# A change to a kernel

A Trainium2 kernel in raw Bass. Each change is traced through the code before it is run; then its result is given, and at the end why.

## The inputs

From the reference program:

~~~python
kernel_name = 'mk_xattn_ffn_d2_seqx_r8_b64c0d'
~~~

The reference program's inputs, by name, type and shape:

~~~text
x: float32 [16, 128, 256]
fside_S2_0: float32 [128]
ctx_2048: float32 [16, 128, 256]
L0_xattn_k: float32 [16, 256]
L0_ffn_W: float32 [256, 256]
L0_ffn_bias: float32 [256]
L0_ffn_rw1: float32 [64, 256]
L0_ffn_rb1: float32 [64]
L0_ffn_rw2: float32 [32, 64]
L0_ffn_rb2: float32 [32]
L0_ffn_A: float32 [16, 16, 256]
L0_ffn_B: float32 [16, 256, 16]
L0_ffn_gates: float32 [16]
L1_xattn_wq: float32 [256, 256]
L1_xattn_bq: float32 [256]
L1_xattn_wkv: float32 [512, 256]
L1_xattn_bkv: float32 [512]
L1_xattn_wp: float32 [256, 256]
L1_xattn_bp: float32 [256]
L1_ffn_router_w: float32 [32, 256]
L1_ffn_expert_bias: float32 [32]
L1_ffn_gate_w: float32 [32, 128, 256]
L1_ffn_up_w: float32 [32, 128, 256]
L1_ffn_down_w: float32 [32, 256, 128]
L1_ffn_shared_gate_w: float32 [128, 256]
L1_ffn_shared_up_w: float32 [128, 256]
L1_ffn_shared_down_w: float32 [256, 128]
~~~

## The kernel

This version passes the check below. Parts that the changes do not touch are left out, as marked.

~~~python
from contextlib import ExitStack
import numpy as np
import concourse.bass as bass
from concourse import mybir
F32 = mybir.dt.float32
BF16 = mybir.dt.bfloat16
U32 = mybir.dt.uint32
ALU = mybir.AluOpType
ACT = mybir.ActivationFunctionType
AX = mybir.AxisListType
NB = 16
NE = 32
GB = 4
MAGIC = 12582912.0
PACK = [("ident", 128), ("par", 2), ("cols", 4), ("rw1", 128), ("rw2", 16),
        ("W", 512), ("A", 512), ("B", 512), ("wk", 512), ("wv", 512), ("rw", 64)]
# ... lines 17 to 22 left out
ROWS = [("skip", 128), ("bias", 256), ("rb2", 16), ("gates", 16), ("bq", 256), ("bv", 256), ("bp", 256), ("eb", 32), ("iota", 32)]
# ... lines 24 to 29 left out
class Engine:
    def __init__(self, sem):
        self.sem, self.count, self.queue, self.seen = sem, 0, [], {}
    def _waits(self, waits):
        for w in waits:
            if w is None:
                continue
            if isinstance(w, list):
                self._waits(w)
                continue
            sem, val = w
            if self.seen.get(id(sem), 0) < val:
                self.seen[id(sem)] = val
                self.queue.append(lambda e, s=sem, v=val: e.wait_ge(s, v))
    def __call__(self, fn, *waits, inc=True):
        self._waits(waits)
        if not inc:
            self.queue.append(fn)
            return None
        self.count += 1
        self.queue.append(lambda e: fn(e).then_inc(self.sem, 1))
        return (self.sem, self.count)
    def dma(self, sem, out, in_, *waits):
        self._waits(waits)
        sem[1] += 16
        self.queue.append(lambda e: e.dma_start(out, in_).then_inc(sem[0], 16))
        return (sem[0], sem[1])
    def run(self, e):
# ... lines 58 to 73 stand in the diff
        def sb(name, shape, dt=F32):
            return ctx.enter_context(nc.sbuf_tensor(name, shape, dt))
        def sem(name):
            return ctx.enter_context(nc.semaphore(name))
# ... lines 78 to 81 left out
        PE, DVE, AC, PO, SP = (Engine(sem(n)) for n in ("s_pe", "s_dve", "s_act", "s_pool", "s_sp"))
        xs = sb("xs", [128, NB, 256])
        cT = sb("cT", [128, 2, NB, 128])
# ... lines 85 to 93 left out
        ident = P("ident")
        psum = Ring([ctx.enter_context(nc.psum_tensor(f"ps{i}", [128, 512], F32)) for i in range(6)])
        psO = Ring([ctx.enter_context(nc.psum_tensor(f"po{i}", [128, 512], F32)) for i in range(2)])
# ... lines 97 to 100 left out
        t_x, t_cT = [None] * 4, [None] * 4
        def load_group(g):
            s = slice(GB * g, GB * g + GB)
            t_x[g] = SP.dma(d_x[g], xs[:, s, :], xv[:, s, :])
# ... lines 105 to 114 left out
        half = sb("half", [128, NE])
# ... lines 116 to 124 left out
        c_idb = DVE(lambda e: e.tensor_copy(idb[:, :], ident), t_pk)
        cols = P("cols")
        c_nrb = DVE(lambda e: e.tensor_scalar(nrb1[:, :], cols[0:64, 1:2], -1.0, None, ALU.mult))
        c_bk = [DVE(lambda e, c=c: e.tensor_scalar(bkm[:, c, :], P("par"), cols[:, 2 + c:3 + c], None, ALU.mult))
                for c in range(2)]
# ... lines 130 to 149 stand in the diff
            return pi, p, t
# ... lines 151 to 154 left out
        wtb = big[:, 1, 1536:1792].bitcast(BF16)
# ... lines 156 to 165 stand in the diff
            t = DVE(lambda e: e.reciprocal(wsm[:, 4:6], wsm[:, 2:4]), t)
            tt = []
            for c in range(2):
                s = slice(256 * c, 256 * c + 256)
                u = DVE(lambda e, wv=wv, c=c, s=s: e.tensor_scalar(wtmp[:, s], wv[:, c, :], wsm[:, 4 + c:5 + c], MAGIC,
                                                                ALU.mult, ALU.add), t)
                u = DVE(lambda e, s=s: e.tensor_scalar(wtb[:, s], wtmp[:, s], -MAGIC, None, ALU.add), u)
                u = DVE(lambda e, c=c: e.tensor_scalar(wdg[:, c, :], ident, wsm[:, 2 + c:3 + c], None, ALU.mult), t)
# ... lines 174 to 215 stand in the diff
                for c in range(2):
                    m = 128 * c + 64 * hh
                    i0 = vT[:, m:m + 64].rearrange("p (h i) -> p h i", h=8).unsqueeze(3).broadcast_to((128, 8, 8, 8))
                    i1 = cT[:, c, b, 64 * hh:64 * hh + 64].rearrange("p (h j) -> p h j", h=8).unsqueeze(2)\
                        .broadcast_to((128, 8, 8, 8))
                    o = kv[:, c, b % GB, :].rearrange("p (h i j) -> p h i j", h=8, i=8)
                    t = PO(lambda e, o=o, i0=i0, i1=i1: e.tensor_tensor(o, i0, i1, ALU.mult), te, wk, t_cT[g])
# ... lines 223 to 238 stand in the diff
                                                 s[:, c, :].unsqueeze(2).broadcast_to((128, 16, 8)), ALU.mult), t)
            s_r.done(si, t2)
            T["u", b] = (ui, u, t2)
# ... lines 242 to 250 stand in the diff
                po = p[:, :].rearrange("p (b h c) -> p b h c", b=GB, h=2)[:, :, h2, :]
                parts = [(0, 0)] if co == 0 else [(0, 1), (1, 0)]
                for n, (ci, d) in enumerate(parts):
                    last = h2 == 1 and n == len(parts) - 1
# ... lines 255 to 265 stand in the diff
            psum.done(pi, t)
            t = DVE(lambda e: e.tensor_reduce(AT[:, co, :, 16 * hp:16 * hp + 16].rearrange("p b (h j) -> p b h j", h=2),
                                              z[:, :].rearrange("p (b h i j) -> p b h j i", b=GB, h=2, i=8),
                                              AX.X, ALU.add), t, wa)
            z_r.done(zi, t)
            T["ATt", g] = t
        def A4(b):
            g = b // GB
            ai, AT, _ = T["AT", g]
            ui, u, tu = T["u", b]
# ... lines 276 to 283 stand in the diff
        xT_r = ring("xT", [128, 256], 4)
        hb_r = ring("hb", [64, 3, 128], 3)
        lg_r = ring("lg", [128, 80], 4)
        ix_r = ring("ix", [128, 8], 3, U32)
# ... lines 288 to 331 stand in the diff
            t = DVE(lambda e: e.tensor_scalar(c2, R("iota")[:, 0:16], ixf[:, 0:1], s[:, 0:1], ALU.is_equal, ALU.mult),
                    t, ti)
            t2 = DVE(lambda e: e.tensor_scalar(co, R("iota")[:, 0:16], ixf[:, 1:2], s[:, 1:2], ALU.is_equal, ALU.mult))
            t = DVE(lambda e: e.tensor_tensor(co, co, c2, ALU.add), t, t2)
            T["co", b] = (li, co, t)
# ... lines 337 to 363 stand in the diff
                   w, te, inc=False)
            for c in range(2):
                t = PE(lambda e, c=c: e.matmul(p[:, 0:256], wxT[:, 128 * c:128 * c + 128],
                                               P("B")[:, 256 * c:256 * c + 256], start=False, stop=(c == 1)),
# ... lines 368 to 373 stand in the diff
        xi_r = ring("xi", [128, 256], 2)
        xib_r = ring("xib", [128, 256], 2, BF16)
        xiT_r = ring("xiT", [128, 256], 2, BF16)
        q_r = ring("q", [128, 256], 2)
        qT_r = ring("qT", [128, 256], 3)
        kz_r = ring("kz", [128, 2, 2, 128], 3)
        v_r = ring("v", [128, 256], 3)
        sm_r = ring("sm", [128, 64], 4)
        P_r = ring("P", [128, 512], 3)
        PT_r = ring("PT", [128, 512], 3)
        o_r = ring("o", [128, 256], 2)
        def quantized(src, t, sc):
# ... lines 386 to 408 stand in the diff
            xiT_r.done(k, t)
# ... lines 410 to 422 stand in the diff
                                                            bias=bkm[:, o, m:m + 1], scale=P("par")[:, m:m + 1]),
# ... lines 424 to 453 stand in the diff
        def C2(b):
            ki, kz, tk_ = T["kz", b]
            vi, v, tv = T["v", b]
# ... lines 457 to 510 stand in the diff
                    t, tpv, w)
            psO.done(oi, t)
            T["o", b] = (i, o, t)
# ... lines 514 to 523 stand in the diff
            sm_r.done(si, t)
            t = DVE(lambda e: e.tensor_tensor(xs[:, b, :], xs[:, b, :], wt[:, :], ALU.add), t, T["xc", b])
            w_r.done(wi, t)
            T["xC", b] = t
        x4 = tk[:, :, :].rearrange("p h n -> p (h n)").rearrange("p (c b t) -> p c b t", c=2, b=NB)
# ... lines 529 to 544 stand in the diff
        sc, sb_, ra, rb, rc = (big[:, 0, 512 * i:512 * i + 512] for i in range(5))
        sc, sb_ = (v.rearrange("p (b e) -> p b e", e=NE) for v in (sc, sb_))
        m8 = sb("m8", [128, NB, 8])
        i8 = sb("i8", [128, NB, 8], U32)
        f8 = sb("f8", [128, NB, 8])
# ... lines 550 to 562 stand in the diff
            t = DVE(lambda e: e.reciprocal(B_, B_), t)
            t = DVE(lambda e: e.tensor_tensor(C_, C_, B_, ALU.mult), t, tl)
# ... lines 565 to 574 stand in the diff
                t1 = DVE(lambda e, b=b: e.max(m8[:, b, :], sb_[:, b, :]), t)
                t2 = DVE(lambda e, b=b: e.max_index(i8[:, b, :], m8[:, b, :], sb_[:, b, :]), t1)
            t = DVE(lambda e: e.tensor_copy(f8[:, :, :], i8[:, :, :]), t2)
            io = R("iota").unsqueeze(1).broadcast_to((128, NB, NE))
            A3_, B3_ = (v.rearrange("p (b e) -> p b e", e=NE) for v in (A_, B_))
            for k in range(4):
                o = A3_ if k == 0 else B3_
                t = DVE(lambda e, k=k, o=o: e.tensor_tensor(o, io, f8[:, :, k:k + 1].broadcast_to((128, NB, NE)),
                                                          ALU.is_equal), t)
                if k:
                    t = DVE(lambda e: e.tensor_tensor(A_, A_, B_, ALU.add), t)
            t = DVE(lambda e: e.tensor_tensor(A_, A_, S, ALU.mult), t)
            t = DVE(lambda e: e.tensor_reduce(den[:, 0, :], A3_, AX.X, ALU.add), t)
            t = DVE(lambda e: e.tensor_scalar(den[:, 0, :], den[:, 0, :], 1e-20, None, ALU.add), t)
            t = DVE(lambda e: e.reciprocal(den[:, 1, :], den[:, 0, :]), t)
            t = DVE(lambda e: e.tensor_tensor(pr[:, :, :], A3_, den[:, 1, :].unsqueeze(2).broadcast_to((128, NB, NE)),
                                              ALU.mult), t)
# ... lines 592 to 605 stand in the diff
                                                                 h[:, 128 * k:128 * k + 128], wd[:, :],
                                                                 start=True, stop=True), th, w, inc=(s == 1))
                    if q == 1:
                        hh_r.done(hi, t)
                    tl = []
# ... lines 611 to 685 stand in the diff
            o = cut[0]
            cut[0] += n
            return flat[:, 2560 + o:2560 + o + n]
# ... lines 689 to 702 stand in the diff
            to = SP.dma(d_out, ov[:, GB * g:GB * g + GB, :], xs[:, GB * g:GB * g + GB, :],
                        [T["acc", b] for b in range(GB * g, GB * g + GB)])
# ... lines 705 to 707 left out
        block.scalar(AC.run)
        block.gpsimd(PO.run)
        block.vector(DVE.run)
        block.tensor(PE.run)
def kernel(**inputs):
    import concourse.bacc as bacc
    from concourse.bass_utils import run_bass_kernel_spmd
    I = {k: np.asarray(v) for k, v in inputs.items()}
# ... lines 716 to 723 left out
    put("ident", np.eye(128, dtype=f))
# ... lines 725 to 734 left out
    put("wk", halves(I["L1_xattn_wkv"][:256].T))
    put("wv", halves(I["L1_xattn_wkv"][256:].T))
# ... lines 737 to 750 left out
    down = np.concatenate([I["L1_ffn_down_w"], I["L1_ffn_shared_down_w"][None]])
    gu = np.ascontiguousarray(np.concatenate([up(gate), up(upw)], 3))
    wd = np.ascontiguousarray(down.transpose(0, 2, 1))
    arrays = {"in_x": np.ascontiguousarray(I["x"]), "in_ctxT": ctxT, "in_tk": tk,
              "in_pack": pack, "in_qp": qp, "in_rows": rows, "in_gu": gu, "in_wd": wd}
    nc = bacc.Bacc("TRN2", target_bir_lowering=False, num_devices=1)
    args = [nc.dram_tensor(n, v.shape, mybir.dt.from_np(v.dtype), kind="ExternalInput").ap() for n, v in arrays.items()]
    args.append(nc.dram_tensor("out_0", (16, 128, 256), F32, kind="ExternalOutput").ap())
# ... lines 759 to 761 left out
~~~

## The check

Each version is built for the chip and then run in the instruction-level simulator with its race detector on. The run must end, and the outputs must be finite and agree with the reference within bounds. A version can fail by a data race, a semaphore race, a deadlock, NaN or inf, wrong values, a read of memory that it has not written, or a refusal by the build. The simulator fills memory that was never written with NaN and refuses most reads of bytes that still belong to an earlier tile.

## Change 1, to the kernel above

~~~diff
--- before.py
+++ after.py
@@ -58,16 +58,18 @@
         for fn in self.queue:
             fn(e)
 class Ring:
-    def __init__(self, slots):
-        self.slots, self.last, self.n = slots, [[] for _ in slots], 0
+    def __init__(self, slots, last=()):
+        self.slots = slots
+        self.free = [(i, list(last)) for i in range(len(slots))]
     def take(self):
-        i = self.n % len(self.slots)
-        self.n += 1
-        w, self.last[i] = self.last[i], None
-        assert w is not None
+        i, w = self.free.pop(0)
         return i, self.slots[i], w
+    def get(self):
+        while not self.free:
+            yield
+        return self.take()
     def done(self, i, *toks):
-        self.last[i] = list(toks)
+        self.free.append((i, list(toks)))
 def build(nc, a_x, a_ctxT, a_tk, a_pack, a_qp, a_rows, a_gu, a_wd, out):
     ctx = ExitStack()
     with ctx:
@@ -130,20 +132,22 @@
         c_lgb = DVE(lambda e: e.tensor_tensor(lgb[:, :], R("rb2"), R("gates"), ALU.add), t_rows)
         small = ring("small", [128, 16], 8)
         def norm(b, src_ready, out_ring):
-            si, st, w = small.take()
+            si, st, w = yield from small.get()
             stats = st[:, 0:6]
             mv = st[:, 6:8]
             rstd = st[:, 8:9]
             t = DVE(lambda e: e.bn_stats(stats, xs[:, b, :]), src_ready, w)
             t = DVE(lambda e: e.bn_aggr(mv, stats), t)
+            yield
             t = PO(lambda e: e.tensor_tensor(st[:, 9:10], mv[:, 1:2], epsc[:, :], ALU.add), t, c_eps)
             t = PO(lambda e: e.tensor_tensor(rstd, st[:, 9:10], nhalf[:, :], ALU.pow), t, c_nh)
-            i, o, w = out_ring.take()
+            i, o, w = yield from out_ring.get()
+            yield
             t = DVE(lambda e: e.tensor_scalar(o[:, :], xs[:, b, :], mv[:, 0:1], rstd, ALU.subtract, ALU.mult), t, w)
             small.done(si, t)
             return i, o, t
         def transposed(src, t_src):
-            pi, p, w = psum.take()
+            pi, p, w = yield from psum.get()
             for c in range(2):
                 t = PE(lambda e, c=c: e.transpose(p[:, 128 * c:128 * c + 128], src[:, 128 * c:128 * c + 128], ident),
                        t_src, w, t_pk, inc=(c == 1))
@@ -156,10 +160,12 @@
         wsm = sb("wsm", [128, 8])
         wdg = big[:, 1, 1792:2048].rearrange("p (c n) -> p c n", c=2)
         t_wint = []
+        yield
         t_qp = SP.dma(dsem("d_qp"), big[:, 1, 0:1024], a_qp)
         last = None
         for n in range(2):
             wv = big[:, 1, 512 * n:512 * n + 512].rearrange("p (c i) -> p c i", c=2)
+            yield
             t = DVE(lambda e, wv=wv: e.tensor_reduce(wsm[:, 0:2], wv, AX.X, ALU.max, apply_absolute_value=True),
                     t_qp, last)
             t = DVE(lambda e: e.tensor_scalar(wsm[:, 2:4], wsm[:, 0:2], 1.0 / 127.0, 1e-8, ALU.mult, ALU.max), t)
@@ -174,42 +180,60 @@
                 tt.append(u)
             pi, p, w = psum.take()
             pb = p[:, :].bitcast(BF16)
+            yield
             for c in range(2):
                 for k in range(2):
                     o = 256 * k + 128 * c
                     u = PE(lambda e, o=o, c=c, k=k, pb=pb: e.transpose(pb[:, o:o + 128],
                            wtb[:, 256 * c + 128 * k:256 * c + 128 * k + 128], idb[:, :]), w, tt, c_idb)
+            yield
             u2 = DVE(lambda e, n=n, pb=pb: e.tensor_copy(wint[:, n, :, :].rearrange("p a b -> p (a b)"), pb[:, 0:512]), u)
             psum.done(pi, u2)
             pi, p, w = psum.take()
+            yield
             for c in range(2):
                 u = PE(lambda e, c=c, p=p: e.matmul(p[:, 128 * c:128 * c + 128], ones[:, :], wdg[:, c, :],
                                                start=True, stop=True), w, tt, c_ones)
+            yield
             u3 = DVE(lambda e, n=n, p=p: e.tensor_copy(swb[:, n, :], p[:, 0:256]), u)
             psum.done(pi, u3)
             last = [u, u2, u3]
             t_wint.append([u2, u3])
         T = {}
+        jobs = []
+        def spawn(job):
+            jobs.append(job)
+        def need(*key):
+            while key not in T:
+                yield
+        def run_jobs():
+            while jobs:
+                for job in list(jobs):
+                    try:
+                        next(job)
+                    except StopIteration:
+                        jobs.remove(job)
         xn_r = ring("xn", [128, 256], 3)
         vT_r = ring("vT", [128, 256], 9)
         kv_r = Ring([big[:, i, :].rearrange("p (c b n) -> p c b n", c=2, b=GB) for i in range(2)])
-        kv_r.last[1] = list(t_wint[0]) + list(t_wint[1])
+        kv_r.free[1] = (1, t_wint[0] + t_wint[1])
         z_r = ring("z", [128, 512], 3)
         AT_r = ring("AT", [128, 2, GB, 128], 2)
         u_r = ring("u", [128, 2, 128], 6)
         s_r = ring("s", [128, 2, 16], 2)
         w_r = ring("w", [128, 256], 2)
         def A1(b):
-            i, xn, t = norm(b, t_x[b // GB], xn_r)
-            pi, p, tp = transposed(xn, t)
+            i, xn, t = yield from norm(b, t_x[b // GB], xn_r)
+            pi, p, tp = yield from transposed(xn, t)
             xn_r.done(i, tp)
-            vi, vT, wv = vT_r.take()
+            vi, vT, wv = yield from vT_r.get()
+            yield
             te = AC(lambda e: e.activation(vT[:, :], p[:, 0:256], ACT.Copy), tp, wv)
             psum.done(pi, te)
             T["vT", b] = (vi, vT, te)
         def A2(g, hh, b0):
             if b0 == 0:
-                T["kv", g, hh] = kv_r.take()
+                T["kv", g, hh] = yield from kv_r.get()
             ki, kv, wk = T["kv", g, hh]
             for b in (GB * g + b0, GB * g + b0 + 1):
                 vi, vT, te = T["vT", b]
@@ -223,16 +247,18 @@
             T["kvt", g, hh] = t
         def A2s(b):
             vi, vT, te = T["vT", b]
-            ui, u, wu = u_r.take()
-            si, s, ws = s_r.take()
+            ui, u, wu = yield from u_r.get()
+            si, s, ws = yield from s_r.get()
             c3 = cT[:, :, b, :]
             v3 = vT[:, :].rearrange("p (c d) -> p c d", c=2)
             t = PO(lambda e: e.tensor_tensor(u[:, :, :], v3, c3, ALU.mult), te, wu, t_cT[b // GB])
             vT_r.done(vi, t)
             t = PO(lambda e: e.tensor_tensor(u[:, :, :], u[:, :, :],
                                              R("skip").unsqueeze(1).broadcast_to((128, 2, 128)), ALU.mult), t, t_rows)
+            yield
             t = DVE(lambda e: e.tensor_reduce(s[:, :, :], u[:, :, :].rearrange("p c (h i) -> p c h i", h=16),
                                               AX.X, ALU.add), t, ws)
+            yield
             for c in range(2):
                 t2 = PO(lambda e, c=c: e.tensor_tensor(u[:, c, :].rearrange("p (h j) -> p h j", h=16),
                                                  cT[:, c, b, :].rearrange("p (h j) -> p h j", h=16),
@@ -242,9 +268,9 @@
         def A3(g, hp, co):
             ki, kv, _ = T["kv", g, hp // 4]
             if hp == 0 and co == 0:
-                T["AT", g] = AT_r.take()
+                T["AT", g] = yield from AT_r.get()
             ai, AT, wa = T["AT", g]
-            pi, p, w = psum.take()
+            pi, p, w = yield from psum.get()
             for h2 in range(2):
                 h = 2 * hp + h2
                 hl = h % 8
@@ -255,11 +281,12 @@
                     t = PE(lambda e, h=h, hl=hl, ci=ci, d=d, po=po, n=n, L=len(parts): e.matmul(
                         po, tk[:, h, 128 * d:128 * d + 128], kv[:, ci, :, 64 * hl:64 * hl + 64],
                         start=(n == 0), stop=(n == L - 1)), w, T["kvt", g, hp // 4], t_tk, inc=last)
-            zi, z, wz = z_r.take()
+            zi, z, wz = yield from z_r.get()
             x1 = cT[:, co, GB * g:GB * g + GB, 16 * hp:16 * hp + 16].unsqueeze(3).broadcast_to((128, GB, 16, 8))
             if hp % 4 == 3 and co == 1:
                 kv_r.done(ki, t)
                 T["conv"] = t
+            yield
             t = DVE(lambda e: e.tensor_tensor(z[:, :].rearrange("p (b k j) -> p b k j", b=GB, k=16),
                                               p[:, :].rearrange("p (b k j) -> p b k j", b=GB, k=16), x1, ALU.mult),
                     t, wz)
@@ -276,8 +303,9 @@
             t = PO(lambda e: e.tensor_tensor(u[:, :, :], u[:, :, :], AT[:, :, b % GB, :], ALU.add), tu, T["ATt", g])
             if b % GB == GB - 1:
                 AT_r.done(ai, t)
-            pi, p, tp = transposed(u[:, :, :].rearrange("p c d -> p (c d)"), t)
+            pi, p, tp = yield from transposed(u[:, :, :].rearrange("p c d -> p (c d)"), t)
             u_r.done(ui, tp)
+            yield
             t = DVE(lambda e: e.tensor_tensor(xs[:, b, :], p[:, 0:256], xs[:, b, :], ALU.add), tp)
             psum.done(pi, t)
             T["xA", b] = t
@@ -288,44 +316,52 @@
         wx_r = ring("wx", [128, 256], 3)
         wxT_r = ring("wxT", [128, 256], 3)
         def B1(b):
-            i, xn, t = norm(b, T["xA", b], xn_r)
-            pi, p, tp = transposed(xn, t)
+            i, xn, t = yield from norm(b, T["xA", b], xn_r)
+            pi, p, tp = yield from transposed(xn, t)
             xn_r.done(i, tp)
-            vi, xT, wv = xT_r.take()
+            vi, xT, wv = yield from xT_r.get()
+            yield
             te = AC(lambda e: e.activation(xT[:, :], p[:, 0:256], ACT.Copy), tp, wv)
             psum.done(pi, te)
             T["xT", b] = (vi, xT, te)
+            yield
             T["xb", b] = PO(lambda e: e.tensor_tensor(xs[:, b, :], xs[:, b, :], R("bias"), ALU.add), t, t_rows)
         def B2(b):
             vi, xT, te = T["xT", b]
-            pi, p, w = psum.take()
+            pi, p, w = yield from psum.get()
             for c in range(2):
                 t = PE(lambda e, c=c: e.matmul(p[0:64, 0:128], P("rw1")[:, 64 * c:64 * c + 64],
                                                xT[:, 128 * c:128 * c + 128], start=(c == 0), stop=(c == 1)),
                        w, te, inc=(c == 1))
-            hi, hb, wh = hb_r.take()
+            hi, hb, wh = yield from hb_r.get()
+            yield
             t1 = AC(lambda e: e.activation(hb[:, 0, :], p[0:64, 0:128], ACT.Exp, bias=nrb1[:, :], scale=-1.0),
                     t, wh, c_nrb)
+            yield
             t1 = DVE(lambda e: e.tensor_scalar(hb[:, 1, :], hb[:, 0, :], 1.0, None, ALU.add), t1)
             t1 = DVE(lambda e: e.reciprocal(hb[:, 0, :], hb[:, 1, :]), t1)
             t1 = DVE(lambda e: e.scalar_tensor_tensor(out=hb[:, 2, :], in0=p[0:64, 0:128], scalar=cols[0:64, 1:2],
                                                       in1=hb[:, 0, :], op0=ALU.add, op1=ALU.mult), t1)
             psum.done(pi, t1)
-            pi, p2, w = psum.take()
+            pi, p2, w = yield from psum.get()
+            yield
             t = PE(lambda e: e.matmul(p2[:, 0:16], hb[:, 2, :], P("rw2")[0:64, :], start=True, stop=True), w, t1)
             hb_r.done(hi, t)
-            li, lg, wl = lg_r.take()
+            li, lg, wl = yield from lg_r.get()
             L, m8, e2, s, ixf, co = lg[:, 0:16], lg[:, 16:24], lg[:, 24:28], lg[:, 28:32], lg[:, 32:40], lg[:, 48:64]
             c2 = lg[:, 64:80]
+            yield
             t = DVE(lambda e: e.tensor_tensor(L, p2[:, 0:16], lgb[:, :], ALU.add), t, wl, c_lgb)
             psum.done(pi, t)
             t = DVE(lambda e: e.max(m8, L), t)
-            ii, ix, wi = ix_r.take()
+            ii, ix, wi = yield from ix_r.get()
             ti = DVE(lambda e: e.max_index(ix[:, :], m8, L), t, wi)
             ti = DVE(lambda e: e.tensor_copy(ixf, ix[:, :]), ti)
             ix_r.done(ii, ti)
             t = DVE(lambda e: e.tensor_tensor(e2[:, 0:1], m8[:, 1:2], m8[:, 0:1], ALU.subtract), t)
+            yield
             t = AC(lambda e: e.activation(e2[:, 1:2], e2[:, 0:1], ACT.Exp), t)
+            yield
             t = DVE(lambda e: e.tensor_scalar(e2[:, 2:3], e2[:, 1:2], 1.0, None, ALU.add), t)
             t = DVE(lambda e: e.reciprocal(s[:, 0:1], e2[:, 2:3]), t)
             t = DVE(lambda e: e.tensor_tensor(s[:, 1:2], s[:, 0:1], e2[:, 1:2], ALU.mult), t)
@@ -337,27 +373,29 @@
         def B3(b):
             vi, xT, te = T["xT", b]
             li, co, tc = T["co", b]
-            pi, p, w = psum.take()
+            pi, p, w = yield from psum.get()
             for c in range(2):
                 t = PE(lambda e, c=c: e.matmul(p[:, 0:256], xT[:, 128 * c:128 * c + 128],
                                                P("A")[:, 256 * c:256 * c + 256], start=(c == 0), stop=(c == 1)),
                        w, te, inc=(c == 1))
-            wi, wx, ww = wx_r.take()
+            wi, wx, ww = yield from wx_r.get()
+            yield
             t = DVE(lambda e: e.tensor_tensor(wx[:, :].rearrange("p (e r) -> p e r", e=16),
                                               p[:, 0:256].rearrange("p (e r) -> p e r", e=16),
                                               co.unsqueeze(2).broadcast_to((128, 16, 16)), ALU.mult), t, tc, ww)
             psum.done(pi, t)
             lg_r.done(li, t)
-            pi, p2, tp = transposed(wx, t)
+            pi, p2, tp = yield from transposed(wx, t)
             wx_r.done(wi, tp)
-            wj, wxT, ww = wxT_r.take()
+            wj, wxT, ww = yield from wxT_r.get()
+            yield
             t = AC(lambda e: e.activation(wxT[:, :], p2[:, 0:256], ACT.Copy), tp, ww)
             psum.done(pi, t)
             T["wxT", b] = (wj, wxT, t)
         def B4(b):
             vi, xT, te = T["xT", b]
             wj, wxT, tw = T["wxT", b]
-            pi, p, w = psum.take()
+            pi, p, w = yield from psum.get()
             for c in range(2):
                 PE(lambda e, c=c: e.matmul(p[:, 0:256], xT[:, 128 * c:128 * c + 128],
                                            P("W")[:, 256 * c:256 * c + 256], start=(c == 0), stop=False),
@@ -368,6 +406,7 @@
                        tw, inc=(c == 1))
             xT_r.done(vi, t)
             wxT_r.done(wj, t)
+            yield
             t = DVE(lambda e: e.tensor_tensor(xs[:, b, :], p[:, 0:256], xs[:, b, :], ALU.add), t, T["xb", b])
             psum.done(pi, t)
             T["xB", b] = t
@@ -386,23 +425,25 @@
             t = DVE(lambda e: e.tensor_reduce(sc[:, 0:1], src[:, :], AX.X, ALU.max, apply_absolute_value=True), t)
             t = DVE(lambda e: e.tensor_scalar(sc[:, 1:2], sc[:, 0:1], 1.0 / 127.0, 1e-8, ALU.mult, ALU.max), t)
             t = DVE(lambda e: e.reciprocal(sc[:, 2:3], sc[:, 1:2]), t)
-            i, xi, w = xi_r.take()
+            i, xi, w = yield from xi_r.get()
             t0 = DVE(lambda e: e.tensor_scalar(xi[:, :], src[:, :], sc[:, 2:3], MAGIC, ALU.mult, ALU.add), t, w)
-            j, xib, w = xib_r.take()
+            j, xib, w = yield from xib_r.get()
             t = DVE(lambda e: e.tensor_scalar(xib[:, :], xi[:, :], -MAGIC, None, ALU.add), t0, w)
             xi_r.done(i, t)
-            pi, p, w = psum.take()
+            pi, p, w = yield from psum.get()
             pb = p[:, :].bitcast(BF16)
+            yield
             for c in range(2):
                 t = PE(lambda e, c=c: e.transpose(pb[:, 128 * c:128 * c + 128], xib[:, 128 * c:128 * c + 128], idb[:, :]),
                        t, w, c_idb, inc=(c == 1)) or t
             xib_r.done(j, t)
-            k, xiT, w = xiT_r.take()
+            k, xiT, w = yield from xiT_r.get()
+            yield
             t = AC(lambda e: e.activation(xiT[:, :], pb[:, 0:256], ACT.Copy), t, w)
             psum.done(pi, t)
             return k, xiT, t, t0
         def int_product(k, xiT, t, n):
-            pi, p, w = psum.take()
+            pi, p, w = yield from psum.get()
             for c in range(2):
                 t = PE(lambda e, c=c: e.matmul(p[:, 0:256], xiT[:, 128 * c:128 * c + 128], wint[:, n, c, :],
                                                start=(c == 0), stop=(c == 1)), t, w, t_wint[n], inc=(c == 1)) or t
@@ -410,13 +451,14 @@
             return pi, p, t
         def C0(b):
             g = b // GB
-            pi, p, w = psum.take()
+            pi, p, w = yield from psum.get()
             for o in range(2):
                 for c in range(2):
                     t = PE(lambda e, c=c, o=o: e.matmul(
                         p[:, 128 * o:128 * o + 128], P("wk")[:, 256 * c + 128 * o:256 * c + 128 * o + 128],
                         cT[:, c, b, :], start=(c == 0), stop=(c == 1)), w, t_cT[g], t_pk, inc=(c == 1))
-            ki, kz, wk = kz_r.take()
+            ki, kz, wk = yield from kz_r.get()
+            yield
             for o in range(2):
                 for m in range(2):
                     t2 = AC(lambda e, o=o, m=m: e.activation(kz[:, o, m, :], p[:, 128 * o:128 * o + 128], ACT.Identity,
@@ -424,30 +466,36 @@
                             t, wk, c_bk)
             psum.done(pi, t2)
             T["kz", b] = (ki, kz, t2)
-            pi, p2, w = psum.take()
+            pi, p2, w = yield from psum.get()
+            yield
             for c in range(2):
                 t = PE(lambda e, c=c: e.matmul(p2[:, 0:256], cT[:, c, b, :], P("wv")[:, 256 * c:256 * c + 256],
                                                start=(c == 0), stop=(c == 1)), w, inc=(c == 1))
-            vi, v, wv = v_r.take()
+            vi, v, wv = yield from v_r.get()
+            yield
             t = DVE(lambda e: e.tensor_tensor(v[:, :], p2[:, 0:256], R("bv"), ALU.add), t, wv, t_rows)
             psum.done(pi, t)
             T["v", b] = (vi, v, t)
         def C1(b):
-            i, xn, t = norm(b, T["xB", b], xn_r)
+            i, xn, t = yield from norm(b, T["xB", b], xn_r)
+            yield
             T["xc", b] = PO(lambda e: e.tensor_tensor(xs[:, b, :], xs[:, b, :], R("bp"), ALU.add), t, t_rows)
-            si, sm, ws = sm_r.take()
+            si, sm, ws = yield from sm_r.get()
             T["sm", b] = (si, sm)
-            k, xiT, t, t0 = quantized(xn, [t] + ws, sm)
+            k, xiT, t, t0 = yield from quantized(xn, [t] + ws, sm)
             xn_r.done(i, t0)
-            pi, p, t = int_product(k, xiT, t, 0)
-            qi, q, wq = q_r.take()
+            pi, p, t = yield from int_product(k, xiT, t, 0)
+            qi, q, wq = yield from q_r.get()
+            yield
             t = DVE(lambda e: e.scalar_tensor_tensor(out=q[:, :], in0=p[:, 0:256], scalar=sm[:, 1:2], in1=swb[:, 0, :],
                                                      op0=ALU.mult, op1=ALU.mult), t, wq)
             psum.done(pi, t)
+            yield
             t = PO(lambda e: e.tensor_tensor(q[:, :], q[:, :], R("bq"), ALU.add), t)
-            pi, p2, tp = transposed(q, t)
+            pi, p2, tp = yield from transposed(q, t)
             q_r.done(qi, tp)
-            qj, qT, w = qT_r.take()
+            qj, qT, w = yield from qT_r.get()
+            yield
             t = AC(lambda e: e.activation(qT[:, :], p2[:, 0:256], ACT.Copy, scale=0.25), tp, w)
             psum.done(pi, t)
             T["qT", b] = (qj, qT, t)
@@ -457,54 +505,60 @@
             qj, qT, tq = T["qT", b]
             si, sm = T["sm", b]
             mx, sums = sm[:, 4:20].rearrange("p (g k) -> p g k", g=4), sm[:, 20:36]
-            oi, po, wo = psO.take()
+            oi, po, wo = yield from psO.get()
             T["po", b] = (oi, po)
-            def pv(g, Pi, PTi, PTt, tt):
+            def unit(g):
+                pi, p, w = yield from psum.get()
+                r = slice(32 * g, 32 * g + 32)
+                for c in range(2):
+                    t = PE(lambda e, c=c: e.matmul(
+                        p[:, 256 * c:256 * c + 256], qT[r, 128 * c:128 * c + 128],
+                        kz[r, c, :, :].rearrange("p a b -> p (a b)"), start=True, stop=True),
+                        w, tq, tk_, inc=(c == 1))
+                yield
+                t = DVE(lambda e: e.tensor_reduce(mx[:, g, :], p[:, :].rearrange("p (k m) -> p k m", k=4),
+                                                  AX.X, ALU.max, negate=True), t)
+                Pi, Pt, w = yield from P_r.get()
+                yield
+                for k in range(4):
+                    h = 8 * (k // 2) + 2 * g + k % 2
+                    t2 = AC(lambda e, k=k, h=h: e.activation(
+                        Pt[:, 128 * k:128 * k + 128], p[:, 128 * k:128 * k + 128], ACT.Exp, bias=mx[:, g, k:k + 1],
+                        accum_out=sums[:, h:h + 1]), t, w)
+                psum.done(pi, t2)
+                pi, p2, w = yield from psum.get()
+                yield
+                for k in range(4):
+                    t = PE(lambda e, k=k: e.transpose(p2[:, 128 * k:128 * k + 128],
+                                                      Pt[:, 128 * k:128 * k + 128], ident), t2, w, inc=(k == 3))
+                P_r.done(Pi, t)
+                PTi, PTt, w = yield from PT_r.get()
+                yield
+                if g % 2:
+                    t = AC(lambda e: e.activation(PTt[:, :], p2[:, :], ACT.Copy), t, w)
+                else:
+                    t = DVE(lambda e: e.tensor_copy(PTt[:, :], p2[:, :]), t, w)
+                psum.done(pi, t)
+                yield
                 for k in range(4):
                     h = 8 * (k // 2) + 2 * g + k % 2
                     tpv = PE(lambda e, k=k, h=h: e.matmul(po[:, 16 * h:16 * h + 16], PTt[:, 128 * k:128 * k + 128],
                                                           v[:, 16 * h:16 * h + 16], start=True, stop=True),
-                             tt, tv, wo, inc=(k == 3))
+                             t, tv, wo, inc=(k == 3))
                 PT_r.done(PTi, tpv)
-                return tpv
-            pend = None
+                T["unit", b, g] = (t2, tpv)
             for g in range(4):
-                pi, p, w = psum.take()
-                r = slice(32 * g, 32 * g + 32)
-                for c in range(2):
-                    t = PE(lambda e, c=c, r=r, p=p: e.matmul(
-                        p[:, 256 * c:256 * c + 256], qT[r, 128 * c:128 * c + 128],
-                        kz[r, c, :, :].rearrange("p a b -> p (a b)"), start=True, stop=True),
-                        w, tq, tk_, inc=(c == 1))
-                t = DVE(lambda e, g=g, p=p: e.tensor_reduce(mx[:, g, :], p[:, :].rearrange("p (k m) -> p k m", k=4),
-                                                       AX.X, ALU.max, negate=True), t)
-                Pi, Pt, w = P_r.take()
-                for k in range(4):
-                    h = 8 * (k // 2) + 2 * g + k % 2
-                    t2 = AC(lambda e, g=g, p=p, k=k, h=h, Pt=Pt: e.activation(
-                        Pt[:, 128 * k:128 * k + 128], p[:, 128 * k:128 * k + 128], ACT.Exp, bias=mx[:, g, k:k + 1],
-                        accum_out=sums[:, h:h + 1]), t, w)
-                psum.done(pi, t2)
-                if pend is not None:
-                    pv(*pend)
-                pi, p, w = psum.take()
-                for k in range(4):
-                    t = PE(lambda e, k=k, p=p, Pt=Pt: e.transpose(p[:, 128 * k:128 * k + 128],
-                                                             Pt[:, 128 * k:128 * k + 128], ident), t2, w, inc=(k == 3))
-                P_r.done(Pi, t)
-                PTi, PTt, w = PT_r.take()
-                if g % 2:
-                    t = AC(lambda e, p=p, PTt=PTt: e.activation(PTt[:, :], p[:, :], ACT.Copy), t, w)
-                else:
-                    t = DVE(lambda e, p=p, PTt=PTt: e.tensor_copy(PTt[:, :], p[:, :]), t, w)
-                psum.done(pi, t)
-                pend = (g, Pi, PTi, PTt, t)
-            qT_r.done(qj, t)
-            kz_r.done(ki, t)
-            tpv = pv(*pend)
+                spawn(unit(g))
+                yield
+            for g in range(4):
+                yield from need("unit", b, g)
+            t2 = max((T["unit", b, g][0] for g in range(4)), key=lambda t: t[1])
+            tpv = max((T["unit", b, g][1] for g in range(4)), key=lambda t: t[1])
+            qT_r.done(qj, tpv)
+            kz_r.done(ki, tpv)
             v_r.done(vi, tpv)
             t = DVE(lambda e: e.reciprocal(sm[:, 36:52], sums), t2)
-            i, o, w = o_r.take()
+            i, o, w = yield from o_r.get()
             t = DVE(lambda e: e.tensor_tensor(o[:, :].rearrange("p (h d) -> p h d", h=16),
                                               po[:, 0:256].rearrange("p (h d) -> p h d", h=16),
                                               sm[:, 36:52].unsqueeze(2).broadcast_to((128, 16, 16)), ALU.mult),
@@ -514,10 +568,11 @@
         def C3(b):
             i, o, t = T["o", b]
             si, sm = T["sm", b]
-            k, xiT, t, t0 = quantized(o, t, sm)
+            k, xiT, t, t0 = yield from quantized(o, t, sm)
             o_r.done(i, t0)
-            pi, p, t = int_product(k, xiT, t, 1)
-            wi, wt, w = w_r.take()
+            pi, p, t = yield from int_product(k, xiT, t, 1)
+            wi, wt, w = yield from w_r.get()
+            yield
             t = DVE(lambda e: e.scalar_tensor_tensor(out=wt[:, :], in0=p[:, 0:256], scalar=sm[:, 1:2], in1=swb[:, 1, :],
                                                      op0=ALU.mult, op1=ALU.mult), t, w)
             psum.done(pi, t)
@@ -529,16 +584,19 @@
         lg4 = sb("lg4", [128, NB, NE])
         T["x4"] = []
         def D1(b):
-            i, xn, t = norm(b, T["xC", b], xn_r)
-            pi, p, tp = transposed(xn, t)
+            i, xn, t = yield from norm(b, T["xC", b], xn_r)
+            pi, p, tp = yield from transposed(xn, t)
             xn_r.done(i, tp)
+            yield
             te = AC(lambda e: e.activation(x4[:, :, b, :], p[:, 0:256].rearrange("p (c t) -> p c t", c=2), ACT.Copy), tp)
             psum.done(pi, te)
             T["x4"] = [te]
-            pi, p2, w = psum.take()
+            pi, p2, w = yield from psum.get()
+            yield
             for c in range(2):
                 t = PE(lambda e, c=c: e.matmul(p2[:, 0:32], x4[:, c, b, :], P("rw")[:, 32 * c:32 * c + 32],
                                                start=(c == 0), stop=(c == 1)), w, te, inc=(c == 1))
+            yield
             t = DVE(lambda e: e.tensor_copy(lg4[:, b, :], p2[:, 0:32]), t)
             psum.done(pi, t)
             T["lg4"] = t
@@ -550,13 +608,17 @@
         den = sb("den", [128, 2, NB])
         pr = sb("pr", [128, NB, NE])
         def D2():
+            yield
             L = lg4[:, :, :].rearrange("p b e -> p (b e)")
             S = sc[:, :, :].rearrange("p b e -> p (b e)")
             A_, B_, C_ = ra, rb, rc
             t = AC(lambda e: e.activation(A_, L, ACT.Abs), T["lg4"], T["conv"])
             t = AC(lambda e: e.activation(A_, A_, ACT.Exp, scale=-1.0), t)
+            yield
             t = DVE(lambda e: e.tensor_scalar(B_, A_, 1.0, None, ALU.add), t)
+            yield
             tl = AC(lambda e: e.activation(C_, B_, ACT.Ln), t)
+            yield
             t = DVE(lambda e: e.tensor_scalar(B_, B_, -1.0, None, ALU.add), tl)
             t2 = DVE(lambda e: e.tensor_scalar(S, B_, 0.0, None, ALU.is_equal), t)
             t = DVE(lambda e: e.tensor_scalar(B_, B_, 1e-30, None, ALU.max), t2)
@@ -565,10 +627,12 @@
             t = DVE(lambda e: e.tensor_tensor(C_, C_, S, ALU.add), t)
             t = DVE(lambda e: e.tensor_tensor(C_, C_, A_, ALU.mult), t)
             t = DVE(lambda e: e.scalar_tensor_tensor(out=A_, in0=L, scalar=0.0, in1=C_, op0=ALU.max, op1=ALU.add), t)
+            yield
             t = PO(lambda e: e.tensor_tensor(S.rearrange("p (b e) -> p b e", e=NE),
                                              A_.rearrange("p (b e) -> p b e", e=NE),
                                              half[:, :].unsqueeze(1).broadcast_to((128, NB, NE)), ALU.pow), t, c_h)
             ts = t
+            yield
             t = DVE(lambda e: e.tensor_tensor(sb_[:, :, :], sc[:, :, :],
                                               R("eb").unsqueeze(1).broadcast_to((128, NB, NE)), ALU.add), t)
             for b in range(NB):
@@ -592,14 +656,14 @@
             T["pr"] = t
         d_gu = [dsem(f"d_gu{i}") for i in range(3)]
         def D3(e_):
-            gi, gu, wg = gu_r.take()
-            wi, wd, ww = wd_r.take()
+            gi, gu, wg = yield from gu_r.get()
+            wi, wd, ww = yield from wd_r.get()
             SP.dma(d_gu[gi], gu[:, :, :], a_gu[e_], wg)
             tw = SP.dma(d_gu[gi], wd[:, :], a_wd[e_], ww)
             pend = None
             def down(n, hi, h, th):
                 for q in range(2):
-                    pi, p, w = psum.take()
+                    pi, p, w = yield from psum.get()
                     for s in range(2):
                         k = 2 * q + s
                         t = PE(lambda e, k=k, s=s, p=p: e.matmul(p[:, 256 * s:256 * s + 256],
@@ -611,75 +675,95 @@
                     for s in range(2):
                         b = 4 * n + 2 * q + s
                         sl = 1.0 if e_ == NE else pr[:, b, e_:e_ + 1]
+                        yield
                         T["acc", b] = DVE(lambda e, s=s, b=b, p=p, sl=sl: e.scalar_tensor_tensor(
                             out=xs[:, b, :], in0=p[:, 256 * s:256 * s + 256], scalar=sl, in1=xs[:, b, :],
                             op0=ALU.mult, op1=ALU.add), t, T["pr"], T.get(("acc", b)))
                     psum.done(pi, T["acc", b])
                 return t
             for n in range(4):
-                pg, g, w1 = psum.take()
-                pu, u, w2 = psum.take()
+                pg, g, w1 = yield from psum.get()
+                pu, u, w2 = yield from psum.get()
+                yield
                 for m, (dst, w) in enumerate(((g, w1), (u, w2))):
                     for c in range(2):
                         t = PE(lambda e, m=m, dst=dst, c=c, n=n: e.matmul(
                             dst[:, :], gu[:, c, 128 * m:128 * m + 128],
                             x4[:, c, 4 * n:4 * n + 4, :].rearrange("p b t -> p (b t)"),
                             start=(c == 0), stop=(c == 1)), w, tw, T["x4"], inc=(c == 1))
-                ci, gc, w = gc_r.take()
+                ci, gc, w = yield from gc_r.get()
+                yield
                 t1 = DVE(lambda e, gc=gc, g=g: e.tensor_scalar(gc[:, :], g[:, :], 7.0, -7.0, ALU.min, ALU.max), t, w)
                 psum.done(pg, t1)
-                cj, uc, w = uc_r.take()
+                cj, uc, w = yield from uc_r.get()
                 t2 = DVE(lambda e, uc=uc, u=u: e.tensor_scalar(uc[:, :], u[:, :], 7.0, -7.0, ALU.min, ALU.max), t, w)
                 psum.done(pu, t2)
-                ei, eg, w = eg_r.take()
+                ei, eg, w = yield from eg_r.get()
+                yield
                 t3 = AC(lambda e, eg=eg, gc=gc: e.activation(eg[:, 0, :], gc[:, :], ACT.Exp, scale=-1.0), t1, w)
                 t3 = AC(lambda e, eg=eg: e.activation(eg[:, 0, :], eg[:, 0, :], ACT.Identity, bias=1.0), t3)
+                yield
                 t4 = PO(lambda e, uc=uc, gc=gc: e.tensor_tensor(uc[:, :], uc[:, :], gc[:, :], ALU.mult), t2)
                 gc_r.done(ci, t4, t3)
+                yield
                 t3 = DVE(lambda e, eg=eg: e.reciprocal(eg[:, 1, :], eg[:, 0, :]), t3)
-                hi, h, w = hh_r.take()
+                hi, h, w = yield from hh_r.get()
                 th = DVE(lambda e, eg=eg, uc=uc, h=h: e.tensor_tensor(h[:, :], uc[:, :], eg[:, 1, :], ALU.mult),
                          t3, t4, w)
                 uc_r.done(cj, th)
                 eg_r.done(ei, th)
                 if pend:
-                    down(*pend)
+                    yield from down(*pend)
                 pend = (n, hi, h, th)
-            tl = down(*pend)
+            tl = yield from down(*pend)
             gu_r.done(gi, tl)
             wd_r.done(wi, tl)
-        for b in range(6):
-            A1(b)
-        A2(0, 0, 0)
-        A2(0, 0, 2)
-        lag = {"A4": 0, "B1": 1, "B2": 2, "B3": 3, "B4": 4, "C1": 5, "C2": 6, "C3": 7, "D1": 8}
-        fns = {"A4": A4, "B1": B1, "B2": B2, "B3": B3, "B4": B4, "C1": C1, "C2": C2, "C3": C3, "D1": D1}
-        late = []
-        for s in range(NB + GB + 8):
-            if s < NB:
-                g, q = s // GB, s % GB
-                if q < 2:
-                    A2(g, 1, 2 * q)
-                elif g < 3:
-                    A2(g + 1, 0, 2 * (q - 2))
-                A2s(s)
-                if s + 6 < NB:
-                    A1(s + 6)
-            for name in reversed(list(lag)):
-                b = s - GB - lag[name]
-                if 0 <= b < NB:
-                    if name == "C1":
-                        C0(b)
-                    if name == "D1" and s < NB:
-                        late.append(b)
-                        continue
-                    while name == "D1" and late:
-                        D1(late.pop(0))
-                    fns[name](b)
-            if s < NB:
-                for n in range(4):
-                    k = 4 * q + n
-                    A3(g, k // 2, k % 2)
+        def front():
+            for b in range(NB):
+                yield from A1(b)
+        def products():
+            for g in range(NB // GB):
+                for hh in range(2):
+                    for b0 in (0, 2):
+                        yield from need("vT", GB * g + b0 + 1)
+                        yield from A2(g, hh, b0)
+                        yield
+        def skips():
+            for b in range(NB):
+                yield from need("kvt", b // GB, 1)
+                yield from A2s(b)
+        def conv():
+            for g in range(NB // GB):
+                for hp in range(8):
+                    yield from need("kvt", g, hp // 4)
+                    for co in range(2):
+                        yield from A3(g, hp, co)
+                        for _ in range(PACE if g else 0):
+                            yield
+                T["ATdone", g] = True
+        def keys():
+            for b in range(NB):
+                yield from C0(b)
+        def router():
+            for b in range(NB):
+                yield from need("xC", b)
+                yield from need("ATdone", NB // GB - 1)
+                yield from D1(b)
+        def tiles(n):
+            for b in range(n, NB, NT):
+                yield from need("ATdone", b // GB)
+                yield from need("u", b)
+                for f in (A4, B1, B2, B3, B4, C1):
+                    yield from f(b)
+                yield from need("v", b)
+                for f in (C2, C3):
+                    yield from f(b)
+        PACE, NT = 3, 4
+        for n in range(NT):
+            spawn(tiles(n))
+        for job in (conv, products, skips, front, keys, router):
+            spawn(job())
+        run_jobs()
         cut = [0]
         flat = big[:, :, :].rearrange("p a n -> p (a n)")
         def carve(n):
@@ -689,14 +773,18 @@
         gu_r = Ring([carve(512).rearrange("p (c n) -> p c n", c=2) for _ in range(3)])
         wd_r = Ring([carve(256) for _ in range(3)])
         for r_ in (gu_r, wd_r):
-            r_.last = [list(kv_r.last[0]) + list(kv_r.last[1]) for _ in range(3)]
+            r_.free = [(i, [T["conv"]]) for i in range(3)]
         gc_r = Ring([carve(512) for _ in range(2)])
         uc_r = Ring([carve(512) for _ in range(2)])
         eg_r = ring("eg", [128, 2, 512], 2)
         hh_r = Ring([carve(512) for _ in range(2)])
-        D2()
-        for e_ in [NE] + list(range(NE)):
-            D3(e_)
+        def experts():
+            for e_ in [NE] + list(range(NE)):
+                yield from D3(e_)
+        spawn(D2())
+        run_jobs()
+        spawn(experts())
+        run_jobs()
         d_out = dsem("d_out")
         ov = out.rearrange("b d l -> d b l")
         for g in range(4):
~~~

### Trace

1. The diff in order.
   - `Ring` changes from round-robin slots to a `free` list, with a generator `get`.
   - `norm` and `transposed` become generators over `small`, `psum` and `out_ring`.
   - The weight preparation gains bare `yield` lines around its DVE and PE work on `big[:, 1]`, `wsm`, `wint` and `swb`.
   - `jobs`, `spawn`, `need` and `run_jobs` are added, and `kv_r.free[1]` is seeded.
   - A1 to A4, B1 to B4, C0 to C3, D1, D2 and D3 gain `yield` and `yield from`.
   - C2's `pv` becomes four spawned `unit(g)` jobs sharing one `psO` tile.
   - The static schedule becomes jobs with `PACE, NT = 3, 4`.
   - `gu_r` and `wd_r` are seeded with `T["conv"]`, and D2 and the experts are spawned.
   - No tile shape or dtype changes.

2. `Ring`. For `psum`, `free` starts as (0,[])..(5,[]). A take pops the head, and `done(i, toks)` appends the slot with its tokens. The seventh take needs an earlier `done` and receives that user's tokens, so reuse is ordered. In the weight section `psum.take()` is called four times, each followed by `psum.done` before the next take. The slots are 0, 1, 2, 3, and the list never empties. `kv_r.free[1] = (1, t_wint[0] + t_wint[1])` joins two lists of two tokens and is well formed.

3. Which function owns each new `yield`? In `norm`, `transposed`, A1 and the others they sit inside nested `def`s, and each caller uses `yield from` or spawns them as jobs. `transposed` still ends in `return pi, p, t`, which `yield from` delivers. C3's `quantized` and `int_product` calls are converted too, and so is D3's `down`.

4. The weight section differs. After `return pi, p, t` at 12 spaces, the lines `wtb = big[...]`, `wsm = sb("wsm", [128, 8])` and `t_wint = []` stand at 8 spaces. That is the level of `PE, DVE, AC, PO, SP = ...` and `T = {}`, which is the body of `with ctx:` in `build`. The added text reads
   `t_wint = []` / `yield` / `t_qp = SP.dma(...)`,
   with that `yield` at 8 spaces. Inside `for n in range(2):` the further ones are at 12 spaces.

5. Could an omitted line open a function around them? Lines 151 to 154 precede `wtb` and are left out, but a nested `def` at 8 spaces needs a body at 12, and `wtb = ...` is at 8. A header there could not own the `yield`. The enclosing function is therefore `build`, whose `def` is printed at column 0.

6. The consequence in Python: a function whose own body holds `yield` is a generator function. Calling it returns an object and executes none of its body. Before the change `build` was ordinary, so its caller had nothing to iterate. The call sits in left-out lines 759 to 761, which the diff does not alter. A caller that was correct for an ordinary `build` does not advance a generator. So `ctx = ExitStack()` is not reached, no semaphore or tensor is allocated, no `Engine` queue is filled, and `block.scalar(AC.run)` and its neighbours never register anything.

7. Counting instructions for that call: trips n=0 and n=1 of the weight loop issue none, and `SP.dma(d_out, ov[...], xs[...])` for g = 0..3 issues none either. `nc` holds the DRAM declarations made in `kernel`, among them `out_0` (16,128,256). Zero of its 524288 elements are written. There is nothing to wait, so no hang; no two accesses exist, so no race.

8. Would the builder object? No operand is presented to it, and no space is claimed. The Trainium skill does not say how a program with no kernel instructions is handled, so a refusal cannot be derived from the printed lines. The check states that never-written memory is filled with NaN, which makes `out_0` non-finite when compared.

9. The schedule behind the generator deserves a look. `products` runs `A2(g, hh, 0)`, which ends in the unconditional `T["kvt", g, hh] = t`, and then yields. `conv` waits only on `need("kvt", g, hp // 4)`, and is satisfied after two of the four blocks. `A3` reads `kv[:, ci, :, ...]`, all GB = 4 blocks, with the token of the first half. For g=0, hh=0 the blocks 2 and 3 of slot 0 are not yet issued on PO when that matmul is queued. If the body ran, this would be an unordered or unwritten read. Since the body does not run, this fault stays behind the one in step 6.

10. `unit(g)` in C2: the matmuls write disjoint 16-column ranges of `po`, each with `start=True, stop=True`. Does a later start damage a finished range? The Trainium skill's PSUM page says `first_mm` clears bits over the bank and leaves data, and nothing accumulates across units here, so the values hold. `max(..., key=lambda t: t[1])` compares ACT tokens with ACT tokens and PE tokens with PE tokens, which picks the latest count on each engine. This part closes.

11. `gu_r` and `wd_r` seeded with `T["conv"]`: this is the last PE token of `conv`, and `t` in A3 follows all earlier matmuls in PE order. The PO writes of `kv` precede it by dependency for the blocks whose token was waited on. The doubt is the same half-token one as step 9 and is equally unreached.

12. Weighing. The certain fault, independent of any schedule, is that `build` has become a generator that its unchanged caller never drives. The race of step 9 would need that body to execute. With nothing writing `out_0`, the forecast is a run that ends at once with an output of NaN. A finite but wrong output or a refusal of the empty program are lesser possibilities.

Verdict before the run: it produces NaN or inf (chance of passing: 3 in 100).

### Result

The version produced NaN or inf.

~~~text
output 0 (16, 128, 256): relative error nan (under 2e-2 is asked for); farthest at (0, 0, 0): nan for -4.78188419342041; 524288 of 524288 elements are not finite
~~~

## Trying a fix

Steps 4 to 6 found it: all 524288 elements non-finite, from nan at (0, 0, 0), fit a generator `build` never driven. Its six own `yield` lines must go. Step 9's early `T["kvt", g, hh]` would then surface, so only the second half may publish it.

~~~diff
--- before.py
+++ after.py
@@ -161,10 +161,8 @@
         wdg = big[:, 1, 1792:2048].rearrange("p (c n) -> p c n", c=2)
         t_wint = []
-        yield
         t_qp = SP.dma(dsem("d_qp"), big[:, 1, 0:1024], a_qp)
         last = None
         for n in range(2):
             wv = big[:, 1, 512 * n:512 * n + 512].rearrange("p (c i) -> p c i", c=2)
-            yield
             t = DVE(lambda e, wv=wv: e.tensor_reduce(wsm[:, 0:2], wv, AX.X, ALU.max, apply_absolute_value=True),
                     t_qp, last)
@@ -181,5 +179,4 @@
             pi, p, w = psum.take()
             pb = p[:, :].bitcast(BF16)
-            yield
             for c in range(2):
                 for k in range(2):
@@ -187,13 +184,10 @@
                     u = PE(lambda e, o=o, c=c, k=k, pb=pb: e.transpose(pb[:, o:o + 128],
                            wtb[:, 256 * c + 128 * k:256 * c + 128 * k + 128], idb[:, :]), w, tt, c_idb)
-            yield
             u2 = DVE(lambda e, n=n, pb=pb: e.tensor_copy(wint[:, n, :, :].rearrange("p a b -> p (a b)"), pb[:, 0:512]), u)
             psum.done(pi, u2)
             pi, p, w = psum.take()
-            yield
             for c in range(2):
                 u = PE(lambda e, c=c, p=p: e.matmul(p[:, 128 * c:128 * c + 128], ones[:, :], wdg[:, c, :],
                                                start=True, stop=True), w, tt, c_ones)
-            yield
             u3 = DVE(lambda e, n=n, p=p: e.tensor_copy(swb[:, n, :], p[:, 0:256]), u)
             psum.done(pi, u3)
@@ -245,5 +239,6 @@
                     o = kv[:, c, b % GB, :].rearrange("p (h i j) -> p h i j", h=8, i=8)
                     t = PO(lambda e, o=o, i0=i0, i1=i1: e.tensor_tensor(o, i0, i1, ALU.mult), te, wk, t_cT[g])
-            T["kvt", g, hh] = t
+            if b0:
+                T["kvt", g, hh] = t
         def A2s(b):
             vi, vT, te = T["vT", b]
~~~

With no `yield` of its own, `build` runs when called and the nested jobs fill the queues. `kvt` now appears only after all four blocks are queued on PO, so `conv` waits for the last and `skips` cannot free `vT` early. The schedule runs for the first time: a ring cycle among `psum`, `P_r` and `xiT_r`, or an `AT` slot freed by the fourth tile before the others read it, could still show. Passing is more likely than not. Chance of passing: 72 in 100.

The patched version passed the check.

The pass confirms that `build` runs and fills the queues again; the patched version was not run on a chip. The patch cures the fault. The weight section stays outside the jobs, which are spawned later anyway. The `if b0:` guard was not tested alone. `A4` still frees an `AT` slot with the token of `b % GB == GB - 1`, though four `tiles` jobs read it; releasing it after all four would be safer.

## Why change 1 failed

By Python's rule, a function whose own body contains `yield` is a generator function, and a call of it executes nothing until something iterates the result. Before the change `build` held no `yield`, so its caller had nothing to drive. One remaining `yield` at that level would keep the fault.

The output would be wrong on a chip too, since the program holds nothing that computes or stores it; what the buffer would then contain was not tried.

The trace in hindsight. The forecast of the verdict was right. Steps 4 to 6 decided it, and they hold. Steps 6 and 8 lean on the left-out call in `kernel`; the result supports both, and shows that the empty program was not refused. Step 9's second fault is in the code but was masked and never run: `products` sets the key once half the group is queued and then yields, so `conv` could go on with that token. In the patched version `if b0:` removes it and the same doubt in step 11.

To carry over. When straight-line builder code is turned into cooperative jobs, check which `def` owns each added `yield` and whether that function's caller iterates it; also check that a key awaited by `need` is set only after the last part of the work it stands for.
